# A change to a kernel

A Trainium2 kernel in raw Bass. Each change is traced through the code before it is run; then its result is given, and at the end why.

## The inputs

From the reference program:

~~~python
kernel_name = 'mk_prb_d1_jaxref_r4_d58d8e'
_drawn_inputs = setup_inputs
def setup_inputs(seed: int=0):
    np.random.seed(seed)
    _w = jnp.asarray
    def _L0_attn_setup():
        import jax, jax.numpy as jnp
        import numpy as np
        D_MODEL = 256
        N_HEADS = 16
        D_HEAD = D_MODEL // N_HEADS
        SEQ = 1024
        BATCH = 1
        key = jax.random.key(seed)
        kx, kq, kk, kv, ko = jax.random.split(key, 5)
        scale = (1.0 / D_MODEL) ** 0.5
        return {'x': jax.random.normal(kx, (BATCH, SEQ, D_MODEL), dtype=jnp.float32), 'W_Q': jax.random.normal(kq, (D_MODEL, D_MODEL), dtype=jnp.float32) * scale, 'W_K': jax.random.normal(kk, (D_MODEL, D_MODEL), dtype=jnp.float32) * scale, 'W_V': jax.random.normal(kv, (D_MODEL, D_MODEL), dtype=jnp.float32) * scale, 'W_o': jax.random.normal(ko, (D_MODEL, D_MODEL), dtype=jnp.float32) * scale}
    _L0_attn_in = _L0_attn_setup()
    def _L0_ffn_setup():
        import jax, jax.numpy as jnp
        import numpy as np
        E = 16
        F_C = 2.0
        D = 256
        I = 4 * D
        IS = 2 * D
        B, S = (4, 256)
        key = jax.random.key(seed)
        ks = jax.random.split(key, 8)
        w = 0.02
        return {'hidden_states': jax.random.normal(ks[0], (B, S, D), dtype=jnp.float32), 'gate_w': jax.random.normal(ks[1], (E, D), dtype=jnp.float32) * w, 'Wg': jax.random.normal(ks[2], (E, I, D), dtype=jnp.float32) * w, 'Wu': jax.random.normal(ks[3], (E, I, D), dtype=jnp.float32) * w, 'Wd': jax.random.normal(ks[4], (E, D, I), dtype=jnp.float32) * w, 'Sg': jax.random.normal(ks[5], (IS, D), dtype=jnp.float32) * w, 'Su': jax.random.normal(ks[6], (IS, D), dtype=jnp.float32) * w, 'Sd': jax.random.normal(ks[7], (D, IS), dtype=jnp.float32) * w}
    _L0_ffn_in = _L0_ffn_setup()
    _d = {'L0_attn_x': _L0_attn_in['x'], 'L0_attn_W_Q': _L0_attn_in['W_Q'], 'L0_attn_W_K': _L0_attn_in['W_K'], 'L0_attn_W_V': _L0_attn_in['W_V'], 'L0_attn_W_o': _L0_attn_in['W_o'], 'L0_ffn_gate_w': _L0_ffn_in['gate_w'], 'L0_ffn_Wg': _L0_ffn_in['Wg'], 'L0_ffn_Wu': _L0_ffn_in['Wu'], 'L0_ffn_Wd': _L0_ffn_in['Wd'], 'L0_ffn_Sg': _L0_ffn_in['Sg'], 'L0_ffn_Su': _L0_ffn_in['Su'], 'L0_ffn_Sd': _L0_ffn_in['Sd']}
    _x0 = _d['L0_attn_x']
    _d['L0_attn_x'] = jax.random.normal(jax.random.fold_in(jax.random.key(seed), 1), (1, 4096, 256), dtype=_x0.dtype)
    del _x0
    return _d
def setup_inputs(seed=0):
    import zlib
    import numpy as np
    out = dict(_drawn_inputs(seed))
    spreads = {}
    factors = {'L0_ffn_gate_w': 8.0,
     'L0_ffn_Wg': 8.0,
     'L0_ffn_Wu': 8.0,
     'L0_ffn_Wd': 8.0,
     'L0_attn_W_Q': 8.0,
     'L0_attn_W_K': 8.0,
     'L0_attn_W_V': 8.0,
     'L0_attn_W_o': 8.0,
     'L0_ffn_Sg': 8.0,
     'L0_ffn_Su': 8.0,
     'L0_ffn_Sd': 8.0}
    for name, (base, spread) in spreads.items():
        noise = np.random.default_rng([zlib.crc32(name.encode()), seed]).standard_normal(out[name].shape)
        drawn = base * np.exp(spread * noise) if base else spread * noise
        out[name] = jnp.asarray(drawn.astype(out[name].dtype))
    for name, factor in factors.items():
        out[name] = (out[name] * factor).astype(out[name].dtype)
    return out
~~~

## The kernel

This version passes the check below. Parts that the changes do not touch are left out, as marked.

~~~python
import concourse.bass as bass
from concourse import mybir
from contextlib import ExitStack
F32 = mybir.dt.float32
F32R = mybir.dt.float32r
BF16 = mybir.dt.bfloat16
I32 = mybir.dt.int32
U32 = mybir.dt.uint32
ACT = mybir.ActivationFunctionType
ALU = mybir.AluOpType
AX = mybir.AxisListType
P = 128
T = 4096
D = 256
DC = D // P
H = 16
DH = D // H
E = 16
CAP = 2 * T // E
IE = 4 * D
IS = 2 * D
NT = T // P
GT = 512
NG = T // GT
TG = GT // P
# ... lines 26 to 34 stand in the diff
class Core:
    def __init__(self, nc, ctx):
        self.nc, self.ctx = nc, ctx
    def sb(self, name, shape, dt=F32):
        return self.ctx.enter_context(self.nc.sbuf_tensor(name, shape, dt))
    def bank(self, name, dt=F32, n=1):
        return self.ctx.enter_context(self.nc.psum_tensor(name, [P, 512 * n], dt))
    def sem(self, name):
        return self.ctx.enter_context(self.nc.semaphore(name))
class Chain:
    def __init__(self, eng, sem, per=0, i=0):
        self.eng, self.sem, self.n, self.first = eng, sem, 0, (i * per if per else 0)
# ... lines 47 to 53 left out
def wait_alone(k, eng, sem, value):
    eng.wait_ge(sem, value)
# ... lines 56 to 85 stand in the diff
    with ctx:
        X = [c.sb(f"p_x{s}", [P, TG, D]) for s in range(2)]
        XN = [c.sb(f"p_xn{s}", [P, TG, D]) for s in range(2)]
        XS = [c.sb(f"p_xs{s}", [P, DC, GT]) for s in range(2)]
# ... lines 90 to 97 stand in the diff
        SD = c.sb("p_sd", [P, TG])
        Y0 = c.sb("p_y0", [P, TG])
# ... lines 100 to 103 left out
        pQ = [c.bank(f"p_pq{n}") for n in range(4)]
        s_w = c.sem("p_w")
        s_x = [c.sem(f"p_sx{s}") for s in range(2)]
# ... lines 107 to 113 stand in the diff
        xg = x.rearrange("a (g k p) d -> (a g) p k d", k=TG, p=P)
        tabg = k.table.rearrange("(g k p) w -> g p k w", k=TG, p=P)
        vdg = k.vd.rearrange("(g k p) w -> g p k w", k=TG, p=P)
        with nc.Block() as block:
            @block.sync
            def _(eng):
                for s in range(2):
                    eng.dma_start(X[s][:, :, :], xg[s]).then_inc(s_x[s], 16)
                for n, w in enumerate((wq, wk)):
                    eng.dma_start(WQK[:, n, :, :], w.rearrange("(c p) n -> p c n", p=P)).then_inc(s_w, 16)
                eng.dma_start(WVG[:, :, 0:D], wv.rearrange("(c p) n -> p c n", p=P)).then_inc(s_w, 16)
                eng.dma_start(WVG[:, :, D:D + E], gate.rearrange("(c p) n -> p c n", p=P)).then_inc(s_w, 16)
                def load(g, s):
                    wait_alone(k, eng, s_xn, g - 1)
                    eng.dma_start(X[s][:, :, :], xg[g]).then_inc(s_x[s], 16)
                def table(g, s):
                    wait_alone(k, eng, s_xn, g + 1)
                    eng.dma_start(tabg[g][:, :, 0:D], XN[s][:, :, :]).then_inc(s_tab[s], 16)
                def group(i, s, loads, tables):
                    g = 2 * i + s
                    wait_alone(k, eng, s_vev, 4 * (g + 1) + 2)
                    eng.dma_start(vdg[g], VP[s][:, :, :, :].rearrange("p k h w -> p k (h w)")).then_inc(s_vst[s], 16)
                    if loads:
                        load(g + 3, 1 - s)
                    if tables:
                        table(g + 2, s)
# ... lines 140 to 146 stand in the diff
                with eng.Fori(0, NG // 2 - 2) as i:
                    for s in range(2):
                        group(i, s, True, True)
                for n in range(NG - 4, NG):
                    group(n // 2, n % 2, n + 3 < NG, n + 2 < NG)
                k.soft.sync(eng)
                eng.wait_ge(k.soft.s_dq, 16)
                for s in range(2):
                    eng.wait_ge(s_tab[s], 16 * (NG // 2))
                    eng.wait_ge(s_pst[s], 64 * (NG // 2) + 64)
                    eng.wait_ge(s_vst[s], 16 * (NG // 2) + 16)
            @block.vector
            def _(eng):
                ch = Chain(eng, s_dve)
# ... lines 161 to 164 left out
                base = ch.n
# ... lines 166 to 195 left out
                def values(i, s):
                    g = 2 * i + s
                    eng.wait_ge(s_vst[s], 16 * i + 16)
                    for t in range(TG):
                        eng.wait_ge(s_v, 4 * g + t + 1)
                        ps = pV[t % 2]
                        eng.tensor_copy(k.SC[:, :, bass.ds(4 * g + t, 1)].rearrange("p e o -> p (e o)"),
                                        ps[:, D:D + E])
                        eng.tensor_copy(VP[s][:, t, :, 0:DH],
                                        ps[:, 0:D].rearrange("p (h d) -> p h d", h=H)).then_inc(s_vev, 1)
                def rest(i, s):
# ... lines 207 to 216 stand in the diff
                norm(0, 1)
                with eng.Fori(0, NG // 2 - 1) as i:
# ... lines 219 to 228 left out
                eng.wait_ge(s_vev, 4 * NG + 2)
                k.soft.vector(eng)
            @block.scalar
            def _(eng):
                for s in range(2):
                    eng.sem_inc(s_pst[s], 64)
# ... lines 235 to 237 left out
                def rows(g, s):
                    eng.wait_ge(s_tr, g + 1)
                    for d in range(DC):
                        eng.copy(XS[s][:, d, :], pT[d][:, :]).then_inc(s_xs, 1)
                    for d in range(DC):
                        eng.copy(k.XT[:, d, bass.ds(g * GT, GT)], pT[d][:, :]).then_inc(s_xt, 1)
                def group(i, s, ahead, roots):
                    g = 2 * i + s
                    if ahead:
                        rows(g + 1, 1 - s)
                    if roots:
                        root(g + 2)
                    eng.wait_ge(s_pst[s], 64 * i + 64)
# ... lines 251 to 259 stand in the diff
                with eng.Fori(0, NG // 2 - 1) as i:
                    for s in range(2):
                        group(i, s, True, True)
# ... lines 263 to 285 stand in the diff
                    for d in range(DC):
                        for t in range(TG):
                            last = eng.transpose(pT[d][:, t * P:(t + 1) * P], XN[s][:, t, d * P:(d + 1) * P],
                                                 k.identf[:, :])
                    last.then_inc(s_tr, 1)
                def group(i, s, ahead):
                    g = 2 * i + s
                    eng.wait_ge(s_xs, 2 * (g + 1))
                    for t in range(TG):
                        eng.wait_ge(s_vev, 4 * g + t + 1)
                        for d in range(DC):
                            last = eng.matmul(pV[t % 2][:, 0:D + E], XS[s][:, d, t * P:(t + 1) * P],
                                              WVG[:, d, :], start=d == 0, stop=d == DC - 1)
                        last.then_inc(s_v, 1)
# ... lines 300 to 306 stand in the diff
                        last.then_inc(s_qk, 1)
                turn(0, 0)
                eng.wait_ge(s_w, 64)
                with eng.Fori(0, NG // 2 - 1) as i:
                    for s in range(2):
                        group(i, s, True)
                for s in range(2):
                    group(NG // 2 - 1, s, s == 0)
class Scores:
# ... lines 316 to 350 left out
    def vector(self, eng):
        k, MX, ST, SC = self.k, self.MX, self.ST, self.k.SC
        ch = Chain(eng, self.s_d)
# ... lines 354 to 356 left out
        eng.tensor_tensor(SC[:, :, :], SC[:, :, :], wide, ALU.subtract).then_inc(self.s_lg, 1)
# ... lines 358 to 365 left out
def count(eng, k, step):
    step(eng.tensor_tensor(k.CAND[:, :], k.TH[:, :], k.BIT[:, :], ALU.bitwise_or))
    step(eng.tensor_tensor(k.GE[:, :, :], k.SC[:, :, :],
                           k.CAND[:, :, None].bitcast(F32).to_broadcast([P, E, NT]), ALU.is_ge))
    eng.tensor_reduce(k.CN[:, :], k.GE[:, :, :], AX.X, ALU.add).then_inc(k.s_cn, 1)
    step(eng.tensor_scalar(k.BIT[:, :], k.BIT[:, :], 1, None, ALU.logical_shift_right))
# ... lines 372 to 386 left out
class Lists:
# ... lines 388 to 404 left out
        self.s_d, self.s_msk, self.s_pre, self.s_slot, self.s_one, self.s_oh, self.s_ohf = (
            c.sem(f"l_{n}") for n in ("d", "msk", "pre", "slot", "sone", "oh", "ohf"))
        self.s_acc, self.s_idf, self.s_fin, self.s_ids, self.s_dq = (
            c.sem(f"l_{n}") for n in ("acc", "sidf", "fin", "ids", "dq"))
    def slots_dve(self, eng, banks):
        k, flat = self.k, lambda b: b[:, :, :].rearrange("p e t -> p (e t)")
        ch = Chain(eng, self.s_d)
# ... lines 412 to 415 left out
        for S, tot in ((self.SA, banks[0]), (self.SE, banks[2])):
            ch(eng.tensor_tensor_scan(flat(S), flat(k.RUN), tot[:, :], 0.0, ALU.mult, ALU.add))
        ch(eng.tensor_copy(self.N[:, :], self.SA[:, :, NT - 1]))
        for S, tot, loc in ((self.SA, *banks[0:2]), (self.SE, *banks[2:4])):
# ... lines 420 to 423 left out
        for S, M in ((self.SA, self.ABV), (self.SE, self.EQU)):
# ... lines 425 to 430 left out
        eng.sem_inc(self.s_slot, 1)
        eng.sem_inc(self.s_ohf, 2)
    def slots_pe(self, eng, banks, acc):
        k, flat = self.k, lambda b: b[:, :, :].rearrange("p e t -> p (e t)")
        for n, (ps, w, m) in enumerate(zip(banks, (k.onesb, k.before) * 2, (self.ABV,) * 2 + (self.EQU,) * 2)):
# ... lines 436 to 439 left out
    def rows_dve(self, eng, t, s):
        k = self.k
        eng.wait_ge(self.s_ohf, t + 1)
        eng.tensor_tensor(self.ONE[s][:, :, :], k.IOTA[:, None, 0:16].to_broadcast([P, E, 16]),
                          self.HI[:, :, bass.ds(t, 1)].to_broadcast([P, E, 16]), ALU.is_equal).then_inc(self.s_one, 1)
        eng.tensor_tensor(self.OLO[s][:, :, :], k.IOTA[:, None, :].to_broadcast([P, E, 32]),
                          self.LO[:, :, bass.ds(t, 1)].to_broadcast([P, E, 32]), ALU.is_equal)
        eng.wait_ge(self.s_one, t + 1)
        eng.tensor_scalar(self.OHI[s][:, :, 0, :], self.ONE[s][:, :, :], k.PCOL[:, 0:1], None, ALU.mult)
        eng.tensor_scalar(self.OHI[s][:, :, 1, :], self.ONE[s][:, :, :], k.TROW[:, bass.ds(t, 1)], None,
                          ALU.mult).then_inc(self.s_oh, 1)
# ... lines 451 to 458 left out
    def finish_pe(self, eng, acc, out):
# ... lines 460 to 464 left out
        for f in range(4):
            for a in range(2):
                col = 32 * f + 16 * a
# ... lines 468 to 482 left out
def attend(nc, k, shared):
    ctx = ExitStack()
    c = Core(nc, ctx)
    NQ = T // GT
    NB = TG
    NKB = T // P
    BLOCKS = [NB * (j + 1) for j in range(NQ)]
# ... lines 490 to 503 stand in the diff
        pM = [c.bank(f"a_pm{n}") for n in range(3)]
        pS = [c.bank(f"a_ps{n}", n=2) for n in range(2)]
# ... lines 506 to 512 stand in the diff
        WS = [c.sb(f"a_wsh{n}", [P, w.shape[0] // P, w.shape[1]]) for n, w in enumerate(shared)]
        s_ws, s_wh, s_wl = (c.sem(f"a_{n}") for n in ("sws", "wh", "wl"))
        soft = k.soft
        SLOT = [0, 1, 2, 3, 0, 1, 2, 4]
        FETCH = [7, 4, 5, 6, 3, 0, 1, 2]
# ... lines 518 to 524 stand in the diff
        RATE, LAST_RATE = 5.4, 4.9
        SPAN = 5
        UNITS = {t: [("unit", t) + u for u in units(t)] for t in range(NQ)}
# ... lines 528 to 534 stand in the diff
                lists[BEFORE[t + 1] + 1].append(("out", t))
            for n in range(BITS):
                lists[BEFORE[-1] - 4 + 2 * n - (n > 3)].append(("bit", n))
            width = [GT - max(0, b - NB * j) * P for j in range(NQ) for b in range(BLOCKS[j])]
# ... lines 539 to 556 left out
        USES = [u for ls in PLAN for u in ls] + TAIL
        LAST_PLAN = [[u for u in ls if u[0] not in ("unit", "max") or u[1] >= AHEAD] for ls in PLAN]
        LAST_USES = [u for ls in LAST_PLAN for u in ls] + TAIL
        PER = len(USES)
        FIRST = [u for t in range(AHEAD) for u in UNITS[t] + [("max", t)]]
# ... lines 562 to 605 stand in the diff
                    for j in range(NQ):
                        if FETCH[j] > j or not last:
                            wait_alone(k, eng, s_pv, g * ALL + BEFORE[j] + 2)
                            fetch_q(eng, g if FETCH[j] > j else g + 1, FETCH[j])
# ... lines 610 to 623 stand in the diff
                turn(NHG - 1, LAST_USES, True)
                for n in range(2):
                    eng.wait_ge(s_as[n], 16 * (NQ // 2 * NHG + 1))
# ... lines 627 to 637 stand in the diff
                    eng.tensor_copy(k.WSH[n][:, :, 0, :], WS[n][:, :, :]).then_inc(s_wh, 1)
                    eng.wait_ge(s_wh, n + 1)
                    eng.tensor_tensor(k.WSH[n][:, :, 1, :], WS[n][:, :, :], k.WSH[n][:, :, 0, :].bitcast(F32),
                                      ALU.subtract).then_inc(s_wl, 1)
                    eng.wait_ge(s_wl, n + 1)
            @block.vector
            def _(eng):
                def use(g, n, u):
# ... lines 646 to 665 stand in the diff
                        step = Chain(eng, k.s_bis, 4, g * BITS + u[1])
                        step(eng.copy_predicated(k.TH[:, :], k.MK[:, :], k.CAND[:, :]))
                        count(eng, k, step)
                        step.done()
                    else:
                        j = u[1]
                        v = ps[:, :].rearrange("p (b h w) -> p b h w", b=NB, w=VW)
                        eng.wait_ge(s_as[j % 2], g * (16 * NQ // 2) + 16 * (j // 2) + 16)
                        eng.reciprocal(RD[j % 2][:, :, :], v[:, :, :, DH]).then_inc(s_rd, 1)
                        eng.wait_ge(s_rd, g * NQ + j + 1)
                        eng.tensor_tensor(AN[j % 2][:, :, :].rearrange("p b (h d) -> p b h d", h=HG), v[:, :, :, 0:DH],
                                          RD[j % 2][:, :, :, None].to_broadcast([P, NB, HG, DH]),
                                          ALU.mult).then_inc(s_mf, 1)
                def rows(g, n, u):
                    if u[0] == "unit" and u[1:] == (u[1],) + units(u[1])[-1]:
                        j = u[1]
                        eng.wait_ge(s_mf, (g * PER + F if g is not None else 0) + n + 1 + 3)
                        eng.tensor_reduce(NM[j % 2][:, :], MP[j % 2][:, :, 0:j + 1], AX.X, ALU.max,
                                          negate=True).then_inc(s_nm, 1)
# ... lines 685 to 695 left out
            def _(eng):
                with eng.Fori(0, NHG) as g:
                    n = 0
                    for j in range(NQ):
                        for b in range(NB * (j + 1)):
                            off = max(0, b - NB * j) * P
                            for a in range(2):
                                eng.wait_ge(s_st, g * 2 * ALL + 2 * n + a + 1)
                                eng.wait_ge(s_pv, g * ALL + n + 1)
                                eng.activation(PR[b % 2][:, 2 * a:2 * a + 2, off:GT],
                                               pS[a][:, :].rearrange("p (h n) -> p h n", h=2)[:, :, off:GT],
                                               ACT.Exp).then_inc(s_ex, 1)
                            n += 1
                        eng.wait_ge(s_pv, g * ALL + n + 2)
                        eng.copy(OT[j % 2][:, :], pO[:, :]).then_inc(s_ev, 1)
            @block.tensor
            def _(eng):
                def use(g, n, u):
                    ps = pM[n % 3]
                    if g is None:
                        eng.wait_ge(s_mf, n + 1)
                    else:
                        eng.wait_ge(s_mf, g * PER + F + (n + 1 if n > 2 else n + 3))
# ... lines 719 to 730 stand in the diff
                    elif u[0] == "max":
                        eng.wait_ge(s_nm, turned(g, u[1]) + 1)
                        last = eng.transpose(ps[0:HG * NB, 0:P], NM[u[1] % 2][:, :], k.identf[:, :])
                    else:
                        eng.wait_ge(s_ev, g * NQ + u[1] + 2)
# ... lines 736 to 738 left out
                    last.then_inc(s_mb, 1)
                def operands(g, j):
                    eng.wait_ge(s_q[SLOT[j]], QS * filled(g, j))
                    eng.wait_ge(s_kv[j], KV * (g + 1))
                eng.sem_inc(s_mf, 3)
                eng.sem_inc(s_pv, 2)
                eng.sem_inc(s_ex, 2)
# ... lines 746 to 765 stand in the diff
                        eng.wait_ge(s_ex, g * 2 * ALL + 2 * blk + 2 + 2)
                        if b == 0:
                            eng.wait_ge(s_ev, g * NQ + j + 1)
                        for h in range(HG):
                            last = eng.matmul(pO[h * VW:(h + 1) * VW, off:GT], V[:, b, h * VW:(h + 1) * VW],
                                              PR[b % 2][:, h, off:GT], start=b == 0, stop=b == NB * j + NB - 1,
                                              skip_group_check=True)
                        last.then_inc(s_pv, 1)
                    def beside(us):
                        for u in us:
# ... lines 776 to 782 stand in the diff
                            scores(j, b, blk, 0)
# ... lines 784 to 799 left out
def mix(nc, k, x, wo, sg, su, sd, out):
# ... lines 801 to 804 left out
    with ctx:
        W = k.WSH
        XP = [c.sb(f"m_xp{s}", [P, DC, 2, GT], F32R) for s in range(2)]
        X = [c.sb(f"m_x{s}", [P, TG, D]) for s in range(2)]
# ... lines 809 to 829 left out
        with nc.Block() as block:
            @block.sync
            def _(eng):
                def fetch(g, s):
                    eng.dma_start(A[s][:, :, :], ag[g]).then_inc(s_in[s], 16)
                    eng.dma_start(X[s][:, :, :], xg[g]).then_inc(s_in[s], 16)
                for s in range(2):
                    fetch(s, s)
                    eng.sem_inc(s_out[s], 16)
                def store(i, s):
                    wait_alone(k, eng, s_oe, TG * (2 * i + s + 1) + TG)
                    eng.dma_start(og[2 * i + s], O[s][:, :, :]).then_inc(s_out[s], 16)
                with eng.Fori(0, NG // 2 - 1) as i:
                    for s in range(2):
                        store(i, s)
                        fetch(2 * i + s + 2, s)
                for s in range(2):
                    store(NG // 2 - 1, s)
                lists.finish_sync(eng)
                for s in range(2):
                    k.tokens.fetch(eng, s, s)
                for s in range(2):
                    eng.wait_ge(s_out[s], 16 * (NG // 2 + 1))
            @block.gpsimd
            def _(eng):
                with eng.Fori(0, NG // 2) as i:
                    for s in range(2):
                        g = 2 * i + s
                        wait_alone(k, eng, s_dn, IC * g + IC)
                        eng.tensor_copy(XP[s][:, :, HIGH, :], k.XT[:, :, bass.ds(g * GT, GT)]).then_inc(s_xh, 1)
                        wait_alone(k, eng, s_xh, g + 1)
                        low(eng, (XP[s][:, :, HIGH, :], XP[s][:, :, LOW, :]),
                            k.XT[:, :, bass.ds(g * GT, GT)]).then_inc(s_xl, 1)
                for s in range(2):
                    k.tokens.gather(eng, 0, s)
                for s in range(2):
                    eng.wait_ge(k.tokens.s_g[s], 16 * TG)
            @block.scalar
            def _(eng):
                with eng.Fori(0, NG // 2) as i:
                    for s in range(2):
                        g = 2 * i + s
                        for ic in range(IC):
                            m = IC * g + ic
                            if ic < DC:
                                eng.wait_ge(s_t, DC * g + ic + 1)
                                eng.copy(AT[:, ic, HIGH, :], pT[:, :]).then_inc(s_ah, 1)
                            eng.wait_ge(s_gu, m + 1)
                            eng.wait_ge(s_h, m + 1)
                            eng.activation(G[ic % 2][:, :], pG[ic % 2][:, :], ACT.Gelu).then_inc(s_gl, 1)
                            eng.wait_ge(s_h, m + 1 + 2)
                            eng.copy(HP[ic % 4][:, HIGH, :], HF[ic % 2][:, :]).then_inc(s_hh, 1)
            @block.vector
            def _(eng):
                def group(i, s):
                    g = 2 * i + s
                    for ic in range(IC):
                        m = IC * g + ic
                        if ic < DC:
                            eng.wait_ge(s_ah, DC * g + ic + 1)
                            low(eng, (AT[:, ic, HIGH, :], AT[:, ic, LOW, :]), pT[:, :]).then_inc(s_al, 1)
                        eng.wait_ge(s_gl, m + 1)
                        eng.tensor_tensor(HF[ic % 2][:, :], G[ic % 2][:, :], pU[ic % 2][:, :],
                                          ALU.mult).then_inc(s_h, 1)
                        eng.wait_ge(s_hh, m + 1)
                        low(eng, (HP[ic % 4][:, HIGH, :], HP[ic % 4][:, LOW, :]),
                            HF[ic % 2][:, :]).then_inc(s_hl, 1)
                        lists.rows_dve(eng, m, ic % 2)
                    eng.wait_ge(s_dn, IC * (g + 1) + 2 * IC)
                    eng.wait_ge(s_in[s], 32 * i + 32)
                    eng.wait_ge(s_out[s], 16 * i + 16)
                    for t in range(TG):
                        eng.tensor_tensor(O[s][:, t, :], X[s][:, t, :],
                                          pO[t // 2][:, (t % 2) * D:(t % 2 + 1) * D],
                                          ALU.add).then_inc(s_oe, 1)
# ... lines 905 to 910 left out
            def _(eng):
# ... lines 912 to 923 left out
                def rows(lhs, rhs, terms, first, last):
# ... lines 925 to 934 left out
                def group(i, s):
# ... lines 936 to 962 left out
def experts(nc, k, wg, wu, wd, out):
# ... lines 964 to 966 left out
    AHEAD = 3
    with ctx:
# ... lines 969 to 991 left out
        rows = out.rearrange("a t d -> (a t) d")
# ... lines 993 to 1001 left out
        with nc.Block() as block:
            @block.sync
            def _(eng):
# ... lines 1005 to 1026 left out
            def _(eng):
                with eng.Fori(0, E // 2) as i:
                    for s in range(2):
                        e = 2 * i + s
                        eng.wait_ge(s_t, e + 1)
                        eng.wait_ge(s_w4, e + 1)
                        k.tokens.gather(eng, i + 1, s)
                        eng.wait_ge(s_iy[s], 16 * i + 16)
                        wait_alone(k, eng, s_oe, TG * (e + 1) + TG)
                        for t in range(TG):
                            eng.indirect_dma_start(out=rows, out_offset=bass.IndirectOffsetOnAxis(
                                ap=IY[s][:, t:t + 1], axis=0), in_=Y[s][t][:, :], in_offset=None,
                                compute_op=ALU.add).then_inc(s_sc, 16)
                        eng.wait_ge(s_sc, 64 * e + 64)
                        eng.sem_inc(s_add, 1)
                for s in range(2):
                    eng.wait_ge(s_g[s], 64 * (E // 2 + 1))
            @block.scalar
            def _(eng):
# ... lines 1046 to 1062 left out
                with eng.Fori(0, E // 2) as i:
                    for s in range(2):
                        e = 2 * i + s
                        for ic in range(IC):
# ... lines 1067 to 1072 left out
                            eng.copy(HP[ic % 4][:, HIGH, :], HF[ic % 2][:, :]).then_inc(s_hh, 1)
# ... lines 1074 to 1078 left out
            def _(eng):
                def low_gate_up(i, s, ic):
                    m = IC * (2 * i + s) + ic
                    eng.wait_ge(s_guh, m + 1)
                    eng.tensor_tensor(WGUP[:, ic, LOW, :, :], gate_up(s, ic), WGUP[:, ic, HIGH, :, :].bitcast(F32),
                                      ALU.subtract).then_inc(s_gul, 1)
                def low_down(i, s, ic):
                    m = IC * (2 * i + s) + ic
                    eng.wait_ge(s_dh, m + 1)
                    eng.tensor_tensor(WDP[:, ic, LOW, :], WD[s][:, ic, :], WDP[:, ic, HIGH, :].bitcast(F32),
                                      ALU.subtract).then_inc(s_dl, 1)
                def tokens(e, s):
                    for d in range(DC):
                        eng.wait_ge(s_xh, DC * e + d + 1)
                        eng.tensor_tensor(XT[s][:, d, LOW, :], pT[d][:, :], XT[s][:, d, HIGH, :].bitcast(F32),
                                          ALU.subtract).then_inc(s_xl, 1)
# ... lines 1095 to 1098 left out
                with eng.Fori(0, E // 2) as i:
                    for s in range(2):
# ... lines 1101 to 1105 left out
                        for ic in range(IC):
                            m = IC * e + ic
                            eng.wait_ge(s_gl, m + 1)
                            eng.tensor_tensor(HF[ic % 2][:, :], G[ic % 2][:, :], pU[ic % 2][:, :],
                                              ALU.mult).then_inc(s_h, 1)
                            low_gate_up(*ahead(i, s, ic))
                            eng.wait_ge(s_hh, m + 1)
                            eng.tensor_tensor(HP[ic % 4][:, LOW, :], HF[ic % 2][:, :],
                                              HP[ic % 4][:, HIGH, :].bitcast(F32), ALU.subtract).then_inc(s_hl, 1)
# ... lines 1115 to 1120 left out
                        for t in range(TG):
                            eng.tensor_scalar(Y[s][t][:, :], pO[t // 2][:, (t % 2) * D:(t % 2 + 1) * D],
                                              W4[s][:, t:t + 1], None, ALU.mult).then_inc(s_oe, 1)
            @block.tensor
            def _(eng):
# ... lines 1126 to 1153 left out
                eng.sem_inc(s_h, 2)
                eng.sem_inc(s_oe, TG)
                eng.sem_inc(s_xl, DC)
                eng.sem_inc(s_add, 2)
                eng.sem_inc(s_dn, IC)
# ... lines 1159 to 1171 left out
                            down(i, s, ic)
def program(nc, x, wq, wk, wv, wo, gate, wg, wu, wd, sg, su, sd, out):
# ... lines 1174 to 1180 stand in the diff
        k.s_alone = {e: k.sem(f"alone_{n}")
                     for n, e in (("dve", nc.vector.engine), ("pool", nc.gpsimd.engine), ("sp", nc.sync.engine))}
# ... lines 1183 to 1194 left out
def kernel(**inputs):
# ... lines 1196 to 1198 left out
    def turned(name):
        return np.ascontiguousarray(np.swapaxes(np.asarray(inputs[name]), -1, -2))
# ... lines 1201 to 1221 left out
~~~

## The check

Each version is built for the chip and then run in the instruction-level simulator with its race detector on. The run must end, and the outputs must be finite and agree with the reference within bounds. A version can fail by a data race, a semaphore race, a deadlock, NaN or inf, wrong values, a read of memory that it has not written, or a refusal by the build. The simulator fills memory that was never written with NaN and refuses most reads of bytes that still belong to an earlier tile.

## Change 1, to the kernel above

~~~diff
--- before.py
+++ after.py
@@ -26,9 +26,10 @@
 VW = 32
 HG = 4
 NHG = H // HG
-TERMS = [(0, 0), (0, 1), (1, 0), (1, 1), (0, 2), (2, 0)]
+TERMS = [(0, 0), (0, 1), (1, 0)]
 KR = len(TERMS) * DH
-KM = KR + 3
+KM = KR + 2
+HALF = P // 2
 TW = D + E
 NEG = -1e30
 EPS = 1e-5
@@ -56,30 +57,38 @@
     eng.sem_inc(k.s_alone[eng.engine], 1)
 def constants(nc, k):
     k.identf = k.sb("identf", [P, P])
-    k.identb = k.sb("identb", [P, P], BF16)
+    k.half = [k.sb(f"half{n}", [P, P], BF16) for n in range(2)]
     k.before = k.sb("before", [P, P], BF16)
     k.onesf = k.sb("onesf", [P, P])
     k.onesb = k.sb("onesb", [P, P], BF16)
-    k.maskqk = k.sb("maskqk", [P, P], BF16)
-    k.maskkq = k.sb("maskkq", [P, P], BF16)
+    k.maskqk = [k.sb(f"maskqk{n}", [P, P], BF16) for n in range(2)]
+    k.maskkq = [k.sb(f"maskkq{n}", [P, P], BF16) for n in range(2)]
     s = k.sem("s_const")
     with nc.Block() as block:
         @block.gpsimd
         def _(eng):
-            fills = [(k.identf, 0.0), (k.identb, 0.0), (k.onesf, 1.0), (k.onesb, 1.0), (k.before, 1.0),
-                     (k.maskqk, 0.0), (k.maskkq, 0.0)]
+            fills = [(k.identf, 0.0), (k.onesf, 1.0), (k.onesb, 1.0), (k.before, 1.0)]
+            fills += [(b, 0.0) for b in (*k.half, *k.maskqk, *k.maskkq)]
             for buf, v in fills:
                 eng.memset(buf[:, :], v).then_inc(s, 1)
             eng.wait_ge(s, len(fills))
             for buf, op, base, ch, st, fill in [
                 (k.identf, ALU.not_equal, 0, 1, -1, 1.0),
-                (k.identb, ALU.not_equal, 0, 1, -1, 1.0),
                 (k.before, ALU.is_gt, 0, -1, 1, 0.0),
-                (k.maskqk, ALU.is_ge, 0, 1, -1, NEG),
-                (k.maskkq, ALU.is_ge, 0, -1, 1, NEG),
             ]:
                 eng.affine_select(out=buf[:, :], in_=buf[:, :], pattern=[[st, P]], compare_op=op, fill=fill,
                                   base=base, channel_multiplier=ch).then_inc(s, 1)
+            for i in range(2):
+                rows = slice(i * HALF, (i + 1) * HALF)
+                eng.wait_ge(s, len(fills) + 2 + 6 * i)
+                for n in range(2):
+                    for buf, op, ch, st, fill in [
+                        (k.half[n], ALU.not_equal, 1, -1, 1.0),
+                        (k.maskqk[n], ALU.is_ge, 1, -1, NEG),
+                        (k.maskkq[n], ALU.is_ge, -1, 1, NEG),
+                    ]:
+                        eng.affine_select(out=buf[rows, :], in_=buf[rows, :], pattern=[[st, P]], compare_op=op,
+                                          fill=fill, base=ch * n * HALF, channel_multiplier=ch).then_inc(s, 1)
 def project(nc, k, x, wq, wk, wv, gate):
     ctx = ExitStack()
     c = Core(nc, ctx)
@@ -90,8 +99,7 @@
         WQK = c.sb("p_wqk", [P, 2, DC, D])
         WVG = c.sb("p_wvg", [P, DC, D + E])
         VP = [c.sb(f"p_v{s}", [P, TG, H, VW]) for s in range(2)]
-        PTS = [c.sb(f"p_parts{s}", [P, 4, 3, GT], BF16) for s in range(2)]
-        R = c.sb("p_rest", [P, 4, GT])
+        PTS = [c.sb(f"p_parts{s}", [P, 4, 2, GT], F32R) for s in range(2)]
         ST = c.sb("p_st", [P, TG, 6])
         MV = c.sb("p_mv", [P, TG, 2])
         VE = c.sb("p_ve", [P, TG])
@@ -107,7 +115,7 @@
         s_ve, s_sd, s_xn, s_dve = (c.sem(f"p_{n}") for n in ("ve", "sd", "xn_", "dve"))
         s_tab = [c.sem(f"p_tab{s}") for s in range(2)]
         s_tr, s_xs, s_xt, s_qk, s_v, s_vev = (c.sem(f"p_{n}") for n in ("tr", "xs", "sxt", "qk", "v", "vev"))
-        s_hi, s_r, s_mid, s_lo = (c.sem(f"p_{n}") for n in ("hi", "r", "mid", "lo"))
+        s_hi, s_lo = (c.sem(f"p_{n}") for n in ("hi", "lo"))
         s_vst = [c.sem(f"p_vst{s}") for s in range(2)]
         s_pst = [c.sem(f"p_pst{s}") for s in range(2)]
         s_vp = c.sem("p_vp")
@@ -140,7 +148,7 @@
                     for m in range(4):
                         wait_alone(k, eng, s_lo, 4 * g + m + 1 + 4)
                         eng.dma_start(k.qkd[m // 2, :, (m % 2) * P:(m % 2 + 1) * P, bass.ds(g * GT, GT)]
-                                      .rearrange("t r n -> r t n"), PTS[s][:, m, :, :]).then_inc(s_pst[s], 16)
+                                      .rearrange("t r n -> r t n"), PTS[s][:, m, :, :].bitcast(F32)).then_inc(s_pst[s], 16)
                 table(0, 0)
                 load(2, 0)
                 table(1, 1)
@@ -207,10 +215,10 @@
                     g = 2 * i + s
                     for m in range(4):
                         eng.wait_ge(s_hi, 4 * g + m + 1)
-                        eng.wait_ge(s_lo, 4 * g + m + 1)
-                        eng.scalar_tensor_tensor(out=R[:, m, :], in0=pQ[m][:, :], scalar=0.25 if m < 2 else 1.0,
-                                                 in1=PTS[s][:, m, 0, :], op0=ALU.mult,
-                                                 op1=ALU.subtract).then_inc(s_r, 1)
+                        eng.scalar_tensor_tensor(out=PTS[s][:, m, 1, :], in0=pQ[m][:, :],
+                                                 scalar=0.25 if m < 2 else 1.0,
+                                                 in1=PTS[s][:, m, 0, :].bitcast(F32), op0=ALU.mult,
+                                                 op1=ALU.subtract).then_inc(s_lo, 1)
                 for s in range(2):
                     eng.sem_inc(s_vst[s], 16)
                 norm(0, 0)
@@ -251,9 +259,6 @@
                     for m in range(4):
                         eng.wait_ge(s_qk, 4 * g + m + 1)
                         eng.mul(PTS[s][:, m, 0, :], pQ[m][:, :], 0.25 if m < 2 else 1.0).then_inc(s_hi, 1)
-                    for m in range(4):
-                        eng.wait_ge(s_r, 4 * g + m + 1 + 4)
-                        eng.copy(PTS[s][:, m, 1, :], R[:, m, :]).then_inc(s_mid, 1)
                 root(0)
                 root(1)
                 rows(0, 0)
@@ -263,23 +268,11 @@
                 for s in range(2):
                     group(NG // 2 - 1, s, s == 0, False)
                 k.soft.scalar(eng)
-            @block.gpsimd
-            def _(eng):
-                eng.sem_inc(s_lo, 4)
-                def group(i, s):
-                    g = 2 * i + s
-                    for m in range(4):
-                        eng.wait_ge(s_mid, 4 * g + m + 1)
-                        eng.tensor_tensor(PTS[s][:, m, 2, :], R[:, m, :], PTS[s][:, m, 1, :],
-                                          ALU.subtract).then_inc(s_lo, 1)
-                with eng.Fori(0, NG // 2) as i:
-                    for s in range(2):
-                        group(i, s)
             @block.tensor
             def _(eng):
                 eng.sem_inc(s_xt, 2)
                 eng.sem_inc(s_vev, 2)
-                eng.sem_inc(s_r, 4)
+                eng.sem_inc(s_lo, 4)
                 def turn(g, s):
                     eng.wait_ge(s_xn, g + 1)
                     eng.wait_ge(s_xt, 2 * g + 2)
@@ -300,7 +293,7 @@
                     if ahead:
                         turn(g + 1, 1 - s)
                     for m in range(4):
-                        eng.wait_ge(s_r, 4 * g + m + 1)
+                        eng.wait_ge(s_lo, 4 * g + m + 1)
                         for d in range(DC):
                             last = eng.matmul(pQ[m][:, :], WQK[:, m // 2, d, (m % 2) * P:(m % 2 + 1) * P],
                                               XS[s][:, d, :], start=d == 0, stop=d == DC - 1)
@@ -490,14 +483,13 @@
     BEFORE = [sum(BLOCKS[:j]) for j in range(NQ)]
     ALL = sum(BLOCKS)
     with ctx:
-        KT = c.sb("a_k", [KM, HG, T], BF16)
-        QT = [c.sb(f"a_q{n}", [KM, HG, GT], BF16) for n in range(5)]
+        KT = c.sb("a_k", [HALF + KM, 2, T], F32R)
+        QT = [c.sb(f"a_q{n}", [HALF + KM, 2, GT], F32R) for n in range(5)]
         V = c.sb("a_v", [P, NKB, HG * VW])
         PR = [c.sb(f"a_p{n}", [P, HG, GT]) for n in range(2)]
         MP = [c.sb(f"a_mp{n}", [P, HG * NB, NQ]) for n in range(2)]
         NM = [c.sb(f"a_nm{n}", [P, HG * NB]) for n in range(2)]
-        R1 = c.sb("a_r1", [HG * NB, P])
-        NB3 = [c.sb(f"a_nb{n}", [HG * NB, 3, P], BF16) for n in range(5)]
+        NMX = [c.sb(f"a_nb{n}", [HG * NB, 2, P], F32R) for n in range(5)]
         OT = [c.sb(f"a_ot{n}", [P, GT]) for n in range(2)]
         RD = [c.sb(f"a_rd{n}", [P, NB, HG]) for n in range(2)]
         AN = [c.sb(f"a_an{n}", [P, NB, HG * DH]) for n in range(2)]
@@ -506,7 +498,7 @@
         pO = c.bank("a_po")
         s_kv = [c.sem(f"a_kv{n}") for n in range(NQ)]
         s_q = [c.sem(f"a_sq{n}") for n in range(5)]
-        s_one, s_mb, s_mf, s_nm, s_sp, s_nb = (c.sem(f"a_{n}") for n in ("one", "mb", "mf", "snm", "sp", "snb"))
+        s_one, s_mb, s_mf, s_nm, s_sp = (c.sem(f"a_{n}") for n in ("one", "mb", "mf", "snm", "sp"))
         s_nq = [c.sem(f"a_nq{n}") for n in range(5)]
         s_st, s_ex, s_pv, s_ev, s_rd = (c.sem(f"a_{n}") for n in ("st", "ex", "pv", "ev", "srd"))
         s_as = [c.sem(f"a_as{n}") for n in range(2)]
@@ -518,7 +510,7 @@
         def filled(g, j):
             return g * SLOT.count(SLOT[j]) + SLOT[:j].count(SLOT[j]) + 1
         def units(j):
-            return [(h, r, kc) for kc in range(j + 1) for h in range(HG) for r in range(NB)]
+            return [(a, r, kc, i) for kc in range(j + 1) for a in range(2) for r in range(NB) for i in range(2)]
         AHEAD = 3
         START = 8
         BITS = 32 // NHG
@@ -528,7 +520,7 @@
         def weight(u):
             if u[0] == "unit":
                 return (GT if u[4] < u[1] else (u[3] + 1) * P) + 64
-            return {"max": 1200, "out": 1000, "bit": 2000}[u[0]]
+            return {"max": 700, "out": 1000, "bit": 2000}[u[0]]
         def plan():
             lists = [[] for _ in range(ALL)]
             for t in range(NQ - 1):
@@ -562,44 +554,52 @@
         F = len(FIRST)
         def turned(g, t):
             return t if g is None else g * NQ + (t if t >= AHEAD else NQ + t)
-        qv = k.qkd.rearrange("a t (h d) n -> a t d h n", d=DH)
+        qv = k.qkd.rearrange("w t (a i d) n -> w t i d a n", i=2, d=DH)
         vv = k.vd.rearrange("(b p) w -> p b w", p=P)
         av = k.attn.rearrange("(b p) w -> p b w", p=P)
         def fetch_q(eng, g, j):
             for n, (tq, _) in enumerate(TERMS):
-                eng.dma_start(QT[SLOT[j]][n * DH:(n + 1) * DH, :, :],
-                              qv[0, tq, :, bass.ds(g * HG, HG), j * GT:(j + 1) * GT]).then_inc(s_q[SLOT[j]], 16)
+                for i in range(2):
+                    row = i * HALF + n * DH
+                    eng.dma_start(QT[SLOT[j]][row:row + DH, :, :].bitcast(F32),
+                                  qv[0, tq, i, :, bass.ds(g * 2, 2), j * GT:(j + 1) * GT]).then_inc(s_q[SLOT[j]], 16)
         def fetch_kv(eng, g, n):
             for m, (_, tk) in enumerate(TERMS):
-                eng.dma_start(KT[m * DH:(m + 1) * DH, :, n * GT:(n + 1) * GT],
-                              qv[1, tk, :, bass.ds(g * HG, HG), n * GT:(n + 1) * GT]).then_inc(s_kv[n], 16)
+                for i in range(2):
+                    row = i * HALF + m * DH
+                    eng.dma_start(KT[row:row + DH, :, n * GT:(n + 1) * GT].bitcast(F32),
+                                  qv[1, tk, i, :, bass.ds(g * 2, 2), n * GT:(n + 1) * GT]).then_inc(s_kv[n], 16)
             eng.dma_start(V[:, n * NB:(n + 1) * NB, :],
                           vv[:, n * NB:(n + 1) * NB, bass.ds(g * HG * VW, HG * VW)]).then_inc(s_kv[n], 16)
-        KV = 16 * (len(TERMS) + 1)
-        QS = 16 * len(TERMS)
+        KV = 16 * (2 * len(TERMS) + 1)
+        QS = 16 * 2 * len(TERMS)
+        MS = 16 * 2 * 2
         def store_rows(eng, g, j, uses):
             wait_alone(k, eng, s_mf, g * PER + F + uses.index(("out", j)) + 1 + 3)
             eng.dma_start(av[:, j * NB:(j + 1) * NB, bass.ds(g * HG * DH, HG * DH)],
                           AN[j % 2][:, :, :]).then_inc(s_as[j % 2], 16)
-        def store_max(eng, g, t):
+        def store_max(eng, g, t, uses):
             if g is None:
-                eng.wait_ge(s_nb, t + 1)
+                eng.wait_ge(s_mf, uses.index(("max", t)) + 1 + 3)
             else:
-                wait_alone(k, eng, s_nb, turned(g, t) + 1)
-            for n in range(3):
-                eng.dma_start(QT[SLOT[t]][KR + n:KR + n + 1, :, :].rearrange("o h n -> o (h n)"),
-                              NB3[SLOT[t]][:, n, :]).then_inc(s_nq[SLOT[t]], 16)
+                wait_alone(k, eng, s_mf, g * PER + F + uses.index(("max", t)) + 1 + 3)
+            for n in range(2):
+                for i in range(2):
+                    row = i * HALF + KR + n
+                    eng.dma_start(QT[SLOT[t]][row:row + 1, :, :].bitcast(F32).rearrange("o a n -> o (a n)"),
+                                  NMX[SLOT[t]][i * 2 * NB:(i + 1) * 2 * NB, n, :].bitcast(F32)).then_inc(s_nq[SLOT[t]], 16)
         with nc.Block() as block:
             @block.sync
             def _(eng):
                 for n in range(NQ):
                     if n < 4:
                         fetch_q(eng, 0, n)
+                    eng.wait_ge(s_one, 2 * n + 2)
                     fetch_kv(eng, 0, n)
                 for n, w in enumerate(shared):
                     eng.dma_start(WS[n][:, :, :], w.rearrange("(c p) n -> p c n", p=P)).then_inc(s_ws, 16)
                 for t in range(AHEAD):
-                    store_max(eng, None, t)
+                    store_max(eng, None, t, FIRST)
                 for n in range(2):
                     eng.sem_inc(s_as[n], 16)
                 def turn(g, uses, last):
@@ -610,14 +610,14 @@
                         if j:
                             store_rows(eng, g, j - 1, uses)
                         if AHEAD <= j + 1 < NQ:
-                            store_max(eng, g, j + 1)
+                            store_max(eng, g, j + 1, uses)
                     if not last:
                         for n in range(NQ):
                             if n in (4, 6):
-                                store_max(eng, g, (n - 4) // 2)
+                                store_max(eng, g, (n - 4) // 2, uses)
                             wait_alone(k, eng, s_pv, g * ALL + BEFORE[-1] + NB * (n + 1) + 2)
                             fetch_kv(eng, g + 1, n)
-                        store_max(eng, g, AHEAD - 1)
+                        store_max(eng, g, AHEAD - 1, uses)
                     store_rows(eng, g, NQ - 1, uses)
                 with eng.Fori(0, NHG - 1) as g:
                     turn(g, USES, False)
@@ -627,11 +627,14 @@
                 for n in range(NQ):
                     eng.wait_ge(s_kv[n], KV * NHG)
                     eng.wait_ge(s_q[SLOT[n]], QS * NHG * SLOT.count(SLOT[n]))
-                    eng.wait_ge(s_nq[SLOT[n]], 48 * NHG * SLOT.count(SLOT[n]))
+                    eng.wait_ge(s_nq[SLOT[n]], MS * NHG * SLOT.count(SLOT[n]))
             @block.gpsimd
             def _(eng):
-                eng.memset(KT[KR:KM, :, :], 1.0).then_inc(s_one, 1)
-                eng.wait_ge(s_one, 1)
+                for n in range(NQ):
+                    for i in range(2):
+                        eng.memset(KT[i * HALF + 2 * DH:i * HALF + KM, :, n * GT:(n + 1) * GT].bitcast(F32),
+                                   1.0).then_inc(s_one, 1)
+                        eng.wait_ge(s_one, 2 * n + i + 1)
                 soft.gpsimd(eng)
                 eng.wait_ge(s_ws, 16 * len(shared))
                 for n in range(len(shared)):
@@ -646,20 +649,18 @@
                     ps = pM[n % 3]
                     eng.wait_ge(s_mb, (g * PER + F if g is not None else 0) + n + 1)
                     if u[0] == "unit":
-                        _, j, h, r, kc = u
+                        _, j, a, r, kc, i = u
                         w = GT if kc < j else (r + 1) * P
-                        eng.tensor_reduce(MP[j % 2][:, h * NB + r, kc:kc + 1], ps[:, 0:w], AX.X,
+                        row = (i * 2 + a) * NB + r
+                        eng.tensor_reduce(MP[j % 2][:, row, kc:kc + 1], ps[:, 0:w], AX.X,
                                           ALU.max).then_inc(s_mf, 1)
                     elif u[0] == "max":
                         j = u[1]
-                        nb = NB3[SLOT[j]]
+                        nb = NMX[SLOT[j]]
                         eng.tensor_copy(nb[:, 0, :], ps[0:HG * NB, 0:P]).then_inc(s_sp, 1)
-                        eng.wait_ge(s_sp, 2 * turned(g, j) + 1)
-                        eng.tensor_tensor(R1[:, :], ps[0:HG * NB, 0:P], nb[:, 0, :], ALU.subtract).then_inc(s_mf, 1)
-                        eng.wait_ge(s_mf, (g * PER + F if g is not None else 0) + n + 1 + 3)
-                        eng.tensor_copy(nb[:, 1, :], R1[:, :]).then_inc(s_sp, 1)
-                        eng.wait_ge(s_sp, 2 * turned(g, j) + 2)
-                        eng.tensor_tensor(nb[:, 2, :], R1[:, :], nb[:, 1, :], ALU.subtract).then_inc(s_nb, 1)
+                        eng.wait_ge(s_sp, turned(g, j) + 1)
+                        eng.tensor_tensor(nb[:, 1, :], ps[0:HG * NB, 0:P], nb[:, 0, :].bitcast(F32),
+                                          ALU.subtract).then_inc(s_mf, 1)
                     elif u[0] == "bit":
                         eng.tensor_scalar(k.MK[:, :], ps[:, 0:E], CAP - 0.5, None, ALU.is_ge).then_inc(s_mf, 1)
                         wait_alone(k, eng, s_mf, g * PER + F + n + 1 + 3)
@@ -719,12 +720,15 @@
                     if u[0] == "unit" and u == UNITS[u[1]][0]:
                         operands(0 if g is None else g + (u[1] < AHEAD), u[1])
                     if u[0] == "unit":
-                        _, j, h, r, kc = u
+                        _, j, a, r, kc, i = u
                         w = GT if kc < j else (r + 1) * P
-                        q = QT[SLOT[j]][0:KR, h, r * P:(r + 1) * P]
-                        last = eng.matmul(ps[:, 0:w], q, KT[0:KR, h, kc * GT:kc * GT + w], start=True, stop=kc < j)
+                        tile, lo = slice(i * HALF, i * HALF + KR), slice(i * HALF, (i + 1) * HALF)
+                        q = QT[SLOT[j]][tile, a, r * P:(r + 1) * P]
+                        last = eng.matmul(ps[:, 0:w], q, KT[tile, a, kc * GT:kc * GT + w], start=True, stop=kc < j)
                         if kc == j:
-                            last = eng.matmul(ps[:, w - P:w], k.identb[:, :], k.maskqk[:, :], start=False, stop=True)
+                            for m in range(2):
+                                last = eng.matmul(ps[:, w - P:w], k.half[m][lo, :], k.maskqk[m][lo, :],
+                                                  start=False, stop=m == 1)
                     elif u[0] == "bit":
                         eng.wait_ge(k.s_cn, g * BITS + u[1] + 1)
                         last = eng.matmul(ps[:, 0:E], k.onesf[:, :], k.CN[:, :], start=True, stop=True)
@@ -746,20 +750,23 @@
                 eng.sem_inc(s_ev, 1)
                 for n, u in enumerate(FIRST):
                     use(None, n, u)
-                eng.wait_ge(s_one, 1)
+                eng.wait_ge(s_one, 2 * NQ)
                 def turn(g, plan):
                     n = [0]
                     blk = 0
                     def scores(j, b, blk, a):
                         off = max(0, b - NB * j) * P
                         eng.wait_ge(s_ex, g * 2 * ALL + 2 * blk + a - 2 + 1 + 2)
-                        for h in (2 * a, 2 * a + 1):
-                            col = (h % 2) * GT
-                            last = eng.matmul(pS[a][:, col + off:col + GT], KT[0:KM, h, b * P:(b + 1) * P],
-                                              QT[SLOT[j]][0:KM, h, off:GT], start=True, stop=b < NB * j)
-                            if b >= NB * j:
-                                last = eng.matmul(pS[a][:, col + off:col + off + P], k.identb[:, :],
-                                                  k.maskkq[:, :], start=False, stop=True)
+                        for i in range(2):
+                            tile, col = slice(i * HALF, i * HALF + KM), i * GT
+                            last = eng.matmul(pS[a][:, col + off:col + GT], KT[tile, a, b * P:(b + 1) * P],
+                                              QT[SLOT[j]][tile, a, off:GT], start=True, stop=b < NB * j)
+                        if b >= NB * j:
+                            for m in range(2):
+                                for i in range(2):
+                                    lo, col = slice(i * HALF, (i + 1) * HALF), i * GT
+                                    last = eng.matmul(pS[a][:, col + off:col + off + P], k.half[m][lo, :],
+                                                      k.maskkq[m][lo, :], start=False, stop=m == 1)
                         last.then_inc(s_st, 1)
                     def product(j, b, blk):
                         off = max(0, b - NB * j) * P
@@ -776,7 +783,7 @@
                             use(g, n[0], u)
                             n[0] += 1
                     for j in range(NQ):
-                        eng.wait_ge(s_nq[SLOT[j]], 48 * filled(g, j))
+                        eng.wait_ge(s_nq[SLOT[j]], MS * filled(g, j))
                         for b in range(BLOCKS[j]):
                             us = plan[blk]
                             q = (len(us) + 2) // 4
@@ -1174,7 +1181,7 @@
     with ExitStack() as ctx:
         k = Core(nc, ctx)
         k.table = nc.dram_tensor("gather_table", (T, TW), F32, kind="Internal").ap()
-        k.qkd = nc.dram_tensor("qk_parts", (2, 3, D, T), BF16, kind="Internal").ap()
+        k.qkd = nc.dram_tensor("qk_parts", (2, 2, D, T), F32, kind="Internal").ap()
         k.vd = nc.dram_tensor("v_padded", (T, H * VW), F32, kind="Internal").ap()
         k.attn = nc.dram_tensor("attention", (T, D), F32, kind="Internal").ap()
         k.idx = nc.dram_tensor("tokens_of_experts", (E, CAP), U32, kind="Internal").ap()
~~~

### Trace

1. Hunks in order.
   - `TERMS` goes from 6 to 3, so `KR`=48 and `KM`=50; `HALF`=64 is new.
   - Constants: `identb` goes; `half`, `maskqk` and `maskkq` become pairs, filled by rows on semaphore `s`.
   - `project`: `PTS` becomes F32R with 2 parts. `R`, `s_r`, `s_mid` and the gpsimd block go. DVE increments `s_lo`, and PE seeds it.
   - `attend`: `KT` and `QT` are F32R with heads at partitions 0 and 64. `NMX` replaces `NB3` and `R1`. `s_nb` goes.
   - Unit tuples become (a,r,kc,i); the weight of `max` falls to 700.
   - Fetches, `KV`, `QS`, `MS`, `store_max`, the `s_one` protocol, unit and score matmuls and masks change. `qkd` becomes (2,2,D,T) F32.

2. Constants. The fills number 4+6=10, and `wait_ge(s, len(fills))` waits for 10. `identf` and `before` bring 12. The i=0 pass waits 12 and adds 6; the i=1 pass waits 18. Each select follows its memset. For `half[n]` the condition is p + 64n - c ≠ 0, so with p counted from the slice's first row, row p has its 1 at c = p+64n in both halves. `half[0].T@mask[0] + half[1].T@mask[1]` over 64 rows then gives the whole 128-row mask. `maskkq` has base -64n, giving c ≥ p+64n, the same triangle. If the channel were absolute, i=1 would be wrong. The Trainium skill does not say which holds; the base omitting i fits only the relative count.

3. Project handshake. PE runs `sem_inc(s_lo, 4)` first. At g=0, m=0 PE waits 1, met by its own seed. DVE waits `s_hi`≥1, which follows `s_qk`, so no DVE increment can precede the seed. Sync waits 4g+m+5, so 5 at first. At g=3, m=2 PE waits 15 = 4+8+3, meaning DVE finished group 2's m=2. ACT's read of `pQ[m]` ended before `s_hi`, hence before DVE's read, so the bank is free of both readers. The last is g=7, m=3: sync waits 36 = 4+32.

4. Do the removed waits protect anything? ACT loses its `s_r` wait. `PTS` reuse is still held by `s_pst[s]` ≥ 64i+64 (seed 64, four DMAs of 16 per trip). DVE writes part 1 only after `s_hi`, so behind that wait too. `XS[1-s]` is rewritten after `s_tr`≥g+2; PE issues that turn after the previous group's QK matmuls and matmuls complete in order. `root(g+2)` runs ahead of where the old wait of its own group stood; its body is left out. The removed gpsimd block guarded `R` and part 2, and its `s_lo` increments, which release sync's store, now come from DVE.

5. Operands in project. `scalar_tensor_tensor` has one PSUM input, `pQ`, and one SBUF input, `PTS` part 0 bitcast to F32. It computes scale·pQ minus the rounded value. The DMA bitcasts to F32 and `qkd` is F32, so an HWDGE cast is avoided. `PTS` takes 16 KiB each, 32 KiB for two, equal to the old 24 plus `R`'s 8.

6. Head layout. `(a i d)` with i=2, d=16 gives a=8; `ds(g*2,2)` takes heads 4g to 4g+3 as h=2a+i. Scores put i at column i*512 of `pS[a]`, and ACT copies that to `PR[:, 2a:2a+2]`, so h=2a+i agrees with V. In `MP` the row is (i*2+a)*4+r. After the transpose, rows 8i to 8i+7 hold a=0,r=0..3, then a=1. `store_max` flattens them to a*512+r*128+p, 1024 elements on both sides, matching `QT` row 64i+48+n.

7. Who writes `KT` before PE reads it? Memsets cover partitions 32–49 and 96–113, both starting on a quadrant. They would overwrite term 2 at rows 32–47 if late. Sync waits `s_one` ≥ 2n+2 before `fetch_kv(0,n)`, and gpsimd counts 2n+i+1, so both halves of chunk n are down first. Later groups' fetches write only rows 0–47 and 64–111, leaving the ones. Units read 48 rows after `s_kv`; scores wait `s_one`≥16, all memsets. Rows 50–63 are never in a slice.

8. Counts. `KV`=16·7=112: six K DMAs and one V. `QS`=96 for six Q DMAs. `MS`=64 for four max DMAs; slot 0 in group 0 waits 64 at j=0 and 128 at j=4. The ends are `KV*4`=448, and `MS*4*2`=512 for slot 0, all consistent.

9. `s_mf` replacing `s_nb`. Each use increments `s_mf` once; `max` now does so on its last instruction, after both reads of `ps`. The seed is 3, so the first-list wait index+1+3 is exact. In a turn the wait is g*PER+F+index+4, the form `store_rows` has. `s_sp` counts once per max: t=0,1,2 wait 1,2,3; g=0,t=3 waits 4; next group's t=0 waits 9; g=1,t=3 waits 12. Could `NMX[0]` for t=4 be overwritten while t=0's DMA reads it? PE waits `s_nq[0]`≥64 before j=0 scores, and the t=4 transpose comes later, with DVE behind `s_mb`. The order holds.

10. Row tiles on one PSUM bank. The Trainium skill's PSUM page warns that writes from different row tiles to one bank collide. In `scores`, i=0 writes the first bank of `pS[a]` and i=1 the second; masks use `lo` of the same i at the same column. In `use`, a unit and its two masks share one i, and bank n%3 returns only after `s_mf`. The warning does not bite. Each bank has its own start, then non-start masks, with stop on the final one. One increment on the last matmul suffices, as the Trainium skill's TensorE page says matmuls complete in order.

11. Numbers. Hi·hi, hi·lo and lo·hi leave lo·lo out, and the max is two F32R parts. The later stages already split into HIGH and LOW F32R. Score and max use the same products, so the exponent stays near or below 0. Mask -1e30 is finite and exp gives 0.

12. Space. `KT` stays 32 KiB and each `QT` 4 KiB. `NMX` adds 1280 B, `R1` returns 512 B, constants add 768 B: 1.5 KiB, small. Unit tuples keep u[3]=r and u[4]=kc, so `weight` reads right. The planner with weight 700 is partly left out, as is any other user of removed names.

13. Weighing: no fault followed from a printed line. The riskiest new access is the F32R matmul at partition 64 reading `KT` rows shared by memset and DMA, closed by `eng.wait_ge(s_one, 2 * n + 2)`. Remaining doubt is the channel base of the sliced selects and the unseen plan. A pass is expected.

Verdict before the run: it passes the check (chance of passing: 83 in 100).

### Result

The version passed the check. It also gave the right result on a Trainium2 chip.

## Why change 1 passed

A near version failed with a data race:

~~~text
RaceCondition: Serialization hazard (Pool instruction with Q7 core 4 reading SBUF partitions 64-79 then Pool instruction with Q7 core 0 reading SBUF partitions 64-79): the earlier instruction is Pool instruction #17 and engine Pool is only synchronized with Pool instructions through #14 when the current instruction issues; two Q7 cores both reading, or both writing, the same 16 SBUF partitions at the same time can corrupt data and hang the Pool engine (seen on trn2 hardware). Make the Pool engine wait for the earlier instruction's completion before it issues the current one.
Earlier instruction:
[cut]
~~~

From that version to this one:

~~~diff
--- before.py
+++ after.py
@@ -81,4 +81,5 @@
             for i in range(2):
                 rows = slice(i * HALF, (i + 1) * HALF)
+                eng.wait_ge(s, len(fills) + 2 + 6 * i)
                 for n in range(2):
                     for buf, op, ch, st, fill in [
@@ -634,4 +635,5 @@
                         eng.memset(KT[i * HALF + 2 * DH:i * HALF + KM, :, n * GT:(n + 1) * GT].bitcast(F32),
                                    1.0).then_inc(s_one, 1)
+                        eng.wait_ge(s_one, 2 * n + i + 1)
                 soft.gpsimd(eng)
                 eng.wait_ge(s_ws, 16 * len(shared))
~~~

The easiest place to break is the Pool code in `constants`. The selects on `identf` and `before` span all 128 partitions, so Q7 core 4 serves 64-79. The second pass uses `buf[rows, :]` from partition 64, and since the cores are counted from the operand's start, core 0 serves 64-79. Different buffers do not help: the message's rule is that two Q7 cores must not both read, or both write, the same 16 partitions at once, and that Pool must wait for the earlier completion.

`eng.wait_ge(s, len(fills) + 2 + 6 * i)` supplies that wait. Its first value, 12, covers ten memsets and both full-height selects; the second, 18, adds the six lower-half selects. The near version lacked it and was stopped for core 4 then core 0 reading 64-79. The message gives #17 without its operands. Likely it is one of the two full-height selects, because a 64-partition select from 0 uses cores 0 to 3 only.

The near version also lacked `eng.wait_ge(s_one, 2 * n + i + 1)`. Those memsets cover 32-49 and 96-113 and do not overlap each other, so that wait cannot explain this message among them. It completes the memsets before `soft.gpsimd(eng)`, whose body is left out. Either wait alone was not run. The passing version was right on the chip as well.

The trace in hindsight. Step 2 stated the deciding values, 12 and 18, but used them only for "Each select follows its memset". It never asked which Q7 cores serve 64-79, and step 13 ranked the `KT` reads by PE as the riskiest access. The outcome was therefore reached without closing the risk that the near run exposes. Step 7 likewise read the `s_one` waits only as protection for the DMA and PE.

The pass settles step 2's open doubt: the selects' channel counts from the slice's first row, since an absolute count would spoil the upper halves. It also settles the plan with weight 700. Steps 4, 9 and 12 leaned partly on left-out lines: the body of `root`, the placement of uses and the planner.

To carry over. When a change splits Pool instructions by start partition, map each one's Q7 cores from its own start and require a completion wait before a different core reads or writes the same 16 partitions, even in another buffer.
